# A change to a kernel

A Trainium2 kernel in Tile for eight cores. Each change is traced through the code before it is run; then its result is given, and at the end why.

## The inputs

From the reference program:

~~~python
kernel_name = 'mk_vit_tower_postln_d1_tok_img768_r4_d61e68'
~~~

The reference program's inputs, by name, type and shape, before any split over the cores:

~~~text
x: bfloat16 [64, 224, 224, 3]
L0_tok_W: bfloat16 [192, 768]
L0_tok_b: bfloat16 [192]
L0_tok_cls_token: bfloat16 [1, 1, 192]
L0_tok_pos_embed: bfloat16 [1, 197, 192]
L0_attn_w_in: bfloat16 [768, 192]
L0_attn_w_conv: bfloat16 [384, 1, 4]
L0_attn_w_xproj: bfloat16 [33, 384]
L0_attn_w_dt: bfloat16 [384, 1]
L0_attn_b_dt: bfloat16 [384]
L0_attn_a_log: bfloat16 [384, 16]
L0_attn_d_param: bfloat16 [384]
L0_attn_w_out: bfloat16 [192, 384]
L0_ffn_W_qkv: bfloat16 [576, 192]
L0_ffn_b_qkv: bfloat16 [576]
L0_ffn_W_gate: bfloat16 [8, 192]
L0_ffn_b_gate: bfloat16 [8]
L0_ffn_A: bfloat16 [8, 16, 192]
L0_ffn_B_lora: bfloat16 [8, 576, 16]
L0_ffn_W_proj: bfloat16 [192, 192]
L0_ffn_b_proj: bfloat16 [192]
~~~

## The kernel

This version passes the check below.

~~~python
from concourse import mybir
BF = mybir.dt.bfloat16
F32 = mybir.dt.float32
F16 = mybir.dt.float16
F32R = mybir.dt.float32r
AL = mybir.AluOpType
AF = mybir.ActivationFunctionType
AX = mybir.AxisListType
NIMG = 8
T = 197
TP = 198
KA, KB = 116, 82
SHIFT = 24.0
QS = (0, 98)
KW = (98, 99)
def input_shard_spec():
    return {"x": (("core_a", "core_b", "hbm"), None, None, None)}
def kernel(tc, ins, outs):
    nc = tc.nc
    out = outs[0]
    mm, tr = nc.tensor.matmul, nc.tensor.transpose
    V, S, G = nc.vector, nc.scalar, nc.gpsimd
    from contextlib import ExitStack
    with ExitStack() as st:
        cp = st.enter_context(tc.sbuf_pool(name="cp", bufs=1))
        wk = st.enter_context(tc.sbuf_pool(name="wk", bufs=2))
        w4 = st.enter_context(tc.sbuf_pool(name="w4", bufs=4))
        pu = st.enter_context(tc.psum_pool(name="pu", bufs=2))
        py = st.enter_context(tc.psum_pool(name="py", bufs=1))
        pm = st.enter_context(tc.psum_pool(name="pm", bufs=3))
        ld_cm = tc.sbuf_pool(name="ld", bufs=1)
        ld = ld_cm.__enter__()
        def psf(p, n):
            t = pm.tile([128, 512], F32, name="mm", tag="mm")
            return t[:p, :n]
        def psb(p, n):
            t = pm.tile([128, 1024], BF, name="mb", tag="mm")
            return t[:p, :n]
        def psh(p, n):
            t = pm.tile([128, 1024], F16, name="mh", tag="mm")
            return t[:p, :n]
        x = ins["x"]
        xts = {}
        def load_x(b):
            for h in range(2):
                t = wk.tile([98, 768], BF, name="xt", tag="xt", bufs=4)
                src = x[b, h * 112:(h + 1) * 112, :, :].rearrange("(i r) (j w) c -> i j r (w c)", r=16, w=16)
                for i in range(7):
                    nc.sync.dma_start(out=t[i * 14:(i + 1) * 14, :].rearrange("p (r q) -> p r q", r=16), in_=src[i])
                xts[b, h] = t
        wtok = ld.tile([96, 2, 768], BF, name="wtok")
        nc.sync.dma_start(out=wtok[:], in_=ins["L0_tok_W"].rearrange("(m p) k -> p m k", p=96))
        load_x(0)
        pos = ld.tile([99, 2, 192], BF, name="pos")
        for h in range(2):
            nc.gpsimd.dma_start(out=pos[:, h, :], in_=ins["L0_tok_pos_embed"][0, QS[h]:QS[h] + 99, :])
        tokb = ld.tile([96, 2], BF, name="tokb")
        nc.gpsimd.dma_start(out=tokb[:], in_=ins["L0_tok_b"].rearrange("(m p) -> p m", p=96))
        clsT = ld.tile([96, 2], BF, name="clsT")
        nc.gpsimd.dma_start(out=clsT[:], in_=ins["L0_tok_cls_token"][0, 0, :].rearrange("(m p) -> p m", p=96))
        win = ld.tile([128, 6, 192], BF, name="win")
        nc.sync.dma_start(out=win[:], in_=ins["L0_attn_w_in"].rearrange("(j p) k -> p j k", p=128))
        wcv = ld.tile([128, 3, 4], BF, name="wcv")
        nc.sync.dma_start(out=wcv[:], in_=ins["L0_attn_w_conv"].rearrange("(j p) o k -> p j (o k)", p=128))
        wxp = ld.tile([33, 384], BF, name="wxp")
        nc.sync.dma_start(out=wxp[:], in_=ins["L0_attn_w_xproj"][:, :])
        wdtb = ld.tile([128, 3], BF, name="wdtb")
        nc.sync.dma_start(out=wdtb[:], in_=ins["L0_attn_w_dt"].rearrange("(j p) o -> p (j o)", p=128))
        bdt = cp.tile([128, 3], BF, name="bdt")
        nc.sync.dma_start(out=bdt[:], in_=ins["L0_attn_b_dt"].rearrange("(j p) -> p j", p=128))
        alog = ld.tile([128, 3, 16], BF, name="alog")
        nc.sync.dma_start(out=alog[:], in_=ins["L0_attn_a_log"].rearrange("(j p) n -> p j n", p=128))
        dpar = ld.tile([128, 3], BF, name="dpar")
        nc.sync.dma_start(out=dpar[:], in_=ins["L0_attn_d_param"].rearrange("(j p) -> p j", p=128))
        load_x(1)
        wout = ld.tile([96, 2, 384], BF, name="wout")
        nc.sync.dma_start(out=wout[:], in_=ins["L0_attn_w_out"].rearrange("(m p) k -> p m k", p=96))
        wqkv = ld.tile([96, 6, 192], BF, name="wqkv")
        nc.sync.dma_start(out=wqkv[:], in_=ins["L0_ffn_W_qkv"].rearrange("(m p) k -> p m k", p=96))
        wg = ld.tile([8, 192], BF, name="wg")
        nc.sync.dma_start(out=wg[:], in_=ins["L0_ffn_W_gate"][:, :])
        la = ld.tile([128, 192], BF, name="la")
        nc.sync.dma_start(out=la[:], in_=ins["L0_ffn_A"].rearrange("n r d -> (n r) d"))
        lb = ld.tile([96, 6, 8, 16], BF, name="lb")
        for j in range(6):
            nc.sync.dma_start(out=lb[:, j], in_=ins["L0_ffn_B_lora"][:, j * 96:(j + 1) * 96, :].rearrange("n p r -> p n r"))
        wpj = ld.tile([96, 2, 192], BF, name="wpj")
        nc.sync.dma_start(out=wpj[:], in_=ins["L0_ffn_W_proj"].rearrange("(m p) k -> p m k", p=96))
        ones = ld.tile([128, 128], BF, name="ones")
        V.memset(ones[:], 1.0)
        ident = cp.tile([128, 128], BF, name="ident")
        G.affine_select(out=ident[:], in_=ones[:], pattern=[[-1, 128]], compare_op=AL.is_equal, fill=0.0, base=0, channel_multiplier=1)
        identf = cp.tile([128, 128], F32, name="identf")
        V.tensor_copy(identf[:], ident[:])
        identh = cp.tile([128, 128], F16, name="identh")
        V.tensor_copy(identh[:], ident[:])
        identr = cp.tile([128, 128], F32R, name="identr")
        V.tensor_copy(identr[:], ident[:])
        identc = cp.tile([128, 96], BF, name="identc")
        V.memset(identc[96:128], 0.0)
        V.tensor_copy(identc[:96], ident[:96, :96])
        mhalf = cp.tile([128, 2], F32, name="mhalf")
        V.memset(mhalf[:], -0.5)
        sht = cp.tile([128, 1], F32, name="sht")
        V.memset(sht[:], -SHIFT)
        wtr = ld.tile([96, 2, 768], BF, name="wtr")
        for m in range(2):
            eng = V if m == 0 else G
            eng.tensor_copy(wtr[:, m].rearrange("p (q c) -> p c q", c=3), wtok[:, m].rearrange("p (c q) -> p c q", c=3))
        wtT = cp.tile([128, 6, 192], BF, name="wtT")
        for g in range(2):
            ps = psb(128, 576)
            for kk in range(3):
                for m in range(2):
                    k = g * 3 + kk
                    tr(ps[:, kk * 192 + m * 96: kk * 192 + m * 96 + 96], wtr[:, m, k * 128:(k + 1) * 128], ident[:96, :96])
            S.copy(wtT[:, g * 3:(g + 1) * 3, :].rearrange("p a b -> p (a b)"), ps)
        posT = cp.tile([96, 2, T], F32, name="posT")
        ps = psb(96, 400).rearrange("p (m t) -> p m t", m=2)
        for m in range(2):
            for h in range(2):
                tr(ps[:, m, QS[h]:QS[h] + KW[h]], pos[:KW[h], h, m * 96:(m + 1) * 96], ident[:KW[h], :KW[h]])
        tokbf = cp.tile([96, 2], F32, name="tokbf")
        V.tensor_copy(tokbf[:], tokb[:])
        for m in range(2):
            V.tensor_scalar(posT[:, m, 1:], ps[:, m, 1:T], tokbf[:, m:m + 1], None, op0=AL.add)
            V.tensor_tensor(posT[:, m, 0:1], ps[:, m, 0:1], clsT[:, m:m + 1], op=AL.add)
        wcvf = ld.tile([128, 3, 4], F32, name="wcvf")
        V.tensor_copy(wcvf[:], wcv[:])
        dgC = cp.tile([128, 3, 4, 128], F32R, name="dgC")
        for j in range(3):
            for k in range(4):
                G.tensor_scalar(dgC[:, j, k, :], ident[:], wcvf[:, j, k:k + 1], 0.5, op0=AL.mult, op1=AL.mult)
        wiT = cp.tile([128, 2, 768], BF, name="wiT")
        G.memset(wiT[96:128], 0.0)
        for m in range(2):
            ps = psb(96, 768)
            for j in range(6):
                tr(ps[:, j * 128:(j + 1) * 128], win[:, j, m * 96:(m + 1) * 96], ident[:])
            S.copy(wiT[:96, m, 0:384], ps[:, 0:384])
            S.mul(wiT[:96, m, 384:768], ps[:, 384:768], 0.5)
        wdt = cp.tile([128, 3], F32, name="wdt")
        V.tensor_copy(wdt[:], wdtb[:])
        onesh = cp.tile([33, 128], F16, name="onesh")
        V.memset(onesh[:], 1.0)
        wxf = cp.tile([128, 3, 80], F32R, name="wxf")
        V.tensor_scalar(wxf[:], ones[:, 0:80].unsqueeze(1).to_broadcast([128, 3, 80]), 0.0, None, op0=AL.mult)
        ps = psb(128, 108).rearrange("p (j k) -> p j k", j=3)
        for j in range(3):
            tr(ps[:, j, :33], wxp[:, j * 128:(j + 1) * 128], ident[:33, :33])
        V.tensor_copy(wxf[:, :, 32:33], ps[:, :, 0:1])
        V.tensor_copy(wxf[:, :, 0:16], ps[:, :, 1:17])
        V.tensor_copy(wxf[:, :, 64:80], ps[:, :, 17:33])
        amat = cp.tile([128, 3, 16], F32, name="amat")
        S.activation(amat[:], alog[:], AF.Exp)
        V.tensor_scalar(amat[:], amat[:], -1.0, None, op0=AL.mult)
        dparf = cp.tile([128, 3], F32, name="dparf")
        V.tensor_copy(dparf[:], dpar[:])
        dgD = cp.tile([128, 3, 128], F32R, name="dgD")
        for j in range(3):
            V.tensor_scalar(dgD[:, j, :], ident[:], dparf[:, j:j + 1], None, op0=AL.mult)
        xT = [cp.tile([128, 6, 2, T], BF, name=f"xT{p}") for p in range(1)]
        ab = [cp.tile([128, 2, 4, TP], F32, name=f"ab{p}") for p in range(3)]
        h1T = [cp.tile([128, 2, T], F16, name=f"h1T{p}") for p in range(3)]
        for t in xT:
            G.memset(t[:, :, :, 0:1], 0.0)
        for t in ab:
            G.memset(t[:, :, :, 0:1], 0.0)
        for t in h1T:
            G.memset(t[96:128], 0.0)
            G.memset(t[96:97], 1.0)
        hhs = [cp.tile([128, 2, 2, TP], BF, name=f"hh{p}") for p in range(3)]
        hls = [cp.tile([128, 2, 2, TP], BF, name=f"hl{p}") for p in range(3)]
        for t in hhs + hls:
            G.memset(t[:, :, :, T:], 0.0)
            G.memset(t[96:128], 0.0)
        x0r = [cp.tile([128, 2, 4 + TP], F32R, name=f"x0r{p}") for p in range(2)]
        for t in x0r:
            V.tensor_scalar(t[:, :, 0:4], ones[:, 0:8].rearrange("p (a b) -> p a b", a=2), 0.0, None, op0=AL.mult)
        Mp = [[cp.tile([128, 16, k], F16, name=f"M{p}{k}") for k in (KA, KB)] for p in range(4)]
        dTp = [cp.tile([128, 4, 384], F16, name=f"dT{p}") for p in range(2)]
        for a, b in Mp:
            G.memset(a[96:128], 0.0)
            V.memset(b[64:128], 0.0)
        for t in dTp:
            G.memset(t[64:128], 0.0)
        W = {}
        PE, ACT, DVE, POOL = range(4)
        free_at = [0.0] * 4
        ends = {}
        banks = [0.0] * 3
        LAT = 130.0
        def B(eng, cost, after=None, al=0, fr=0, tag=None, lag=0.0):
            return (eng, cost, after, al, fr, tag, lag)
        class Stream:
            def __init__(self, gen, bonus=0.0):
                self.gen, self.bonus, self.prev, self.held = gen, bonus, (0.0, -1), 0
                self.spec = next(gen)
            def start(self):
                eng, cost, after, al, fr, tag, lag = self.spec
                t = free_at[eng]
                if after is None:
                    t = max(t, self.prev[0] + (LAT if self.prev[1] != eng else 60.0))
                else:
                    for k in after:
                        if k is None:
                            t = max(t, self.prev[0] + (LAT if self.prev[1] != eng else 60.0))
                        elif k not in ends:
                            return None
                        else:
                            e = ends[k]
                            t = max(t, e[0] + (LAT if e[1] != eng else 60.0))
                if al and not fr:
                    if not banks:
                        return None
                    t = max(t, min(banks) + LAT)
                elif al and not banks:
                    return None
                return t
            def go(self, t):
                eng, cost, after, al, fr, tag, lag = self.spec
                if al:
                    banks.remove(min(banks))
                end = t + cost
                free_at[eng] = end
                self.prev = (end, eng)
                if fr:
                    banks.append(end)
                if tag is not None:
                    ends[tag] = (end + lag, eng)
                self.spec = next(self.gen, None)
        def schedule(streams):
            while streams:
                best = None
                for q in streams:
                    t = q.start()
                    if t is not None and (best is None or t - q.bonus < best[0]):
                        best = (t - q.bonus, t, q)
                best[2].go(best[1])
                streams = [q for q in streams if q.spec is not None]
        def late_setup():
            yield B(ACT, 900, al=1, fr=1)
            woT = cp.tile([128, 3, 192], F32R, name="woT")
            ps = psb(128, 576).rearrange("p (j k) -> p j k", j=3)
            for j in range(3):
                for m in range(2):
                    tr(ps[:, j, m * 96:(m + 1) * 96], wout[:, m, j * 128:(j + 1) * 128], ident[:96, :96])
            S.copy(woT[:], ps)
            W["woT"] = woT
            yield B(ACT, 900, al=1, fr=1)
            wq = cp.tile([128, 2, 2, 12, 32], BF, name="wq")
            wv = cp.tile([128, 2, 12, 17], BF, name="wv")
            G.memset(wq[:], 0.0)
            G.memset(wv[:], 0.0)
            G.memset(wv[96:97, 1, :, 16:17], 1.0)
            blq = cp.tile([128, 2, 12, 32], BF, name="blq")
            blv = cp.tile([128, 12, 17], BF, name="blv")
            G.memset(blq[:], 0.0)
            G.memset(blv[:], 0.0)
            bq = ins["L0_ffn_b_qkv"]
            for i in range(2):
                nc.sync.dma_start(out=wq[96:97, 1, i, :, 0:16], in_=bq[i * 192:(i + 1) * 192].rearrange("(o h c) -> o h c", o=1, c=16))
            nc.sync.dma_start(out=wv[96:97, 1, :, 0:16], in_=bq[384:576].rearrange("(o h c) -> o h c", o=1, c=16))
            for i in range(3):
                ps = psb(96, 384).rearrange("p (m k) -> p m k", m=2)
                for m in range(2):
                    for jj in range(2):
                        tr(ps[:, m, jj * 96:(jj + 1) * 96], wqkv[:, i * 2 + jj, m * 96:(m + 1) * 96], ident[:96, :96])
                src = ps.rearrange("p m (h c) -> p m h c", c=16)
                if i < 2:
                    for m in range(2):
                        S.copy(wq[:96, m, i, :, 0:16], src[:, m])
                else:
                    for m in range(2):
                        S.copy(wv[:96, m, :, 0:16], src[:, m])
                ps = psb(128, 192)
                for jj in range(2):
                    tr(ps[:, jj * 96:(jj + 1) * 96], lb[:, i * 2 + jj].rearrange("p n r -> p (n r)"), ident[:96, :96])
                src = ps.rearrange("p (h c) -> p h c", c=16)
                dst = blq[:, i, :, 0:16] if i < 2 else blv[:, :, 0:16]
                S.mul(dst, src, 2.0)
                yield B(ACT, 900, al=1, fr=1)
            wga = cp.tile([128, 2, 136], BF, name="wga")
            G.memset(wga[96:128], 0.0)
            nc.sync.dma_start(out=wga[96:97, 1, 0:8], in_=ins["L0_ffn_b_gate"].rearrange("(o n) -> o n", o=1))
            ps = psb(96, 272).rearrange("p (m k) -> p m k", m=2)
            for m in range(2):
                tr(ps[:, m, 0:8], wg[:, m * 96:(m + 1) * 96], ident[:8, :8])
                tr(ps[:, m, 8:136], la[:, m * 96:(m + 1) * 96], ident[:])
            S.copy(wga[:96], ps)
            yield B(ACT, 900, al=1, fr=1)
            wpT = cp.tile([96, 2, 192], BF, name="wpT")
            ps = psb(96, 384).rearrange("p (m k) -> p m k", m=2)
            for m in range(2):
                for j in range(2):
                    tr(ps[:, m, j * 96:(j + 1) * 96], wpj[:, j, m * 96:(m + 1) * 96], ident[:96, :96])
            S.copy(wpT[:], ps)
            rI = cp.tile([128, 192], BF, name="rI")
            G.memset(rI[96:128], 0.0)
            G.memset(rI[:96, 0:96], 0.0)
            G.tensor_copy(rI[:96, 96:192], ident[:96, :96])
            nc.sync.dma_start(out=rI[96:97, :], in_=ins["L0_ffn_b_proj"].rearrange("(o n) -> o n", o=1))
            W.update(wq=wq, wv=wv, blq=blq, blv=blv, wga=wga, wpT=wpT, rI=rI)
            yield B(ACT, 900, al=1, fr=1)
        def fl(ap):
            return ap.rearrange("p b t -> p (b t)")
        def front(p, r):
            first = [("U", 24 * (p - 1))] if p > 0 else []
            if p > 2:
                first.append(("op", 2 * (p - 3) + 1))
            for bb in range(2):
                for h in range(2):
                    xt = xts[2 * p + bb, h]
                    yield B(PE, 300, after=first, al=1)
                    ps = psb(128, 588).rearrange("p (k t) -> p k t", k=6)
                    for k in range(6):
                        tr(ps[:, k, :], xt[:, k * 128:(k + 1) * 128], ident[:98, :98])
                    yield B(ACT, 541, fr=1)
                    S.copy(xT[0][:, :, bb, 1 + h * 98:1 + h * 98 + 98], ps)
            if p < 3:
                load_x(2 * p + 2)
                load_x(2 * p + 3)
            hh, hl = hhs[p % 3], hls[p % 3]
            r.update(hh=hh, hl=hl)
            hf, pss = [], []
            for m in range(2):
                yield B(PE, 1020, al=1)
                ps = psf(96, 394)
                for k in range(6):
                    mm(ps, wtT[:, k, m * 96:(m + 1) * 96], xT[0][:, k].rearrange("p b t -> p (b t)"), start=(k == 0), stop=(k == 5))
                yield B(DVE, 480, fr=1, tag=("hf", p, m))
                f = wk.tile([96, 2, T], F32, name="hf", tag="th", bufs=2)
                V.tensor_tensor(f[:], ps.rearrange("p (b t) -> p b t", b=2), posT[:, m:m + 1, :].to_broadcast([96, 2, T]), op=AL.add)
                yield B(ACT, 422)
                S.copy(hh[:96, m, :, 0:T], f[:])
                yield B(POOL, 883)
                G.tensor_tensor(hl[:96, m, :, 0:T], f[:], hh[:96, m, :, 0:T], op=AL.subtract)
            yield from mamba_in(p, r)
        def inproj(r, c):
            ps = psf(128, 2 * TP)
            i = 0
            for t in (r["hh"], r["hl"]):
                for m in range(2):
                    mm(ps, wiT[:, m, c * 128:(c + 1) * 128], fl(t[:, m]), start=(i == 0), stop=(i == 3))
                    i += 1
            return ps
        def zgate(p, r):
            r["zs"] = [None] * 3
            for j in range(3):
                yield B(PE, 670, after=[None, ("U", 24 * p)] + ([("yz", p - 1, j)] if p > 0 else []), al=1)
                ps = inproj(r, 3 + j)
                yield B(ACT, 381)
                th = wk.tile([128, 2 * TP], F32, name="tz", tag="tz", bufs=1)
                S.activation(th[:], ps, AF.Tanh)
                yield B(DVE, 480, fr=1, tag=("zs", p, j))
                zs = wk.tile([128, 2, TP], F32, name="zs", tag="zs", bufs=3)
                V.scalar_tensor_tensor(fl(zs[:]), th[:], 1.0, ps, op0=AL.add, op1=AL.mult)
                r["zs"][j] = zs
        def mamba_in(p, r):
            xs = [None] * 3
            for j in range(3):
                yield B(PE, 670, al=1)
                ps = inproj(r, j)
                yield B(ACT, 381, fr=1)
                S.copy(x0r[j % 2][:, :, 4:], ps.rearrange("p (b t) -> p b t", b=2))
                yield B(PE, 670, al=1)
                ps = psf(128, 2 * TP)
                for k in range(4):
                    mm(ps, dgC[:, j, k, :], x0r[j % 2][:, :, 1 + k:1 + k + TP], start=(k == 0), stop=(k == 3))
                yield B(ACT, 381, after=[None] + ([("Y", 24 * (p - 1) + 16)] if p > 0 and j == 2 and False else []))
                th = wk.tile([128, 2 * TP], F32, name="th", tag="th", bufs=2)
                S.activation(th[:], ps, AF.Tanh)
                yield B(DVE, 480, fr=1)
                xs[j] = wk.tile([128, 2, TP], F32R, name="xs", tag="xs", bufs=5)
                V.scalar_tensor_tensor(fl(xs[j][:]), th[:], 1.0, ps, op0=AL.add, op1=AL.mult)
            yield B(PE, 510, al=1)
            ps = psf(80, 2 * TP)
            for j in range(3):
                mm(ps, wxf[:, j, :], fl(xs[j][:]), start=(j == 0), stop=(j == 2))
            yield B(ACT, 381, fr=1, tag=("cbc", p), lag=6000.0)
            pj = wk.tile([80, 2, TP], F16, name="pj", tag="pj")
            S.copy(fl(pj[:]), ps)
            scr = nc.dram_tensor(f"cscr{p}", [2, 16, TP], F16)
            nc.sync.dma_start(out=scr[:, :, :].rearrange("b n t -> n b t"), in_=pj[64:80])
            cbcs = []
            for bb in range(2):
                cbc = wk.tile([128, 16, TP], F16, name="cbc", tag="cbc", bufs=4)
                nc.sync.dma_start(out=cbc[:].rearrange("p n t -> p (n t)"),
                                  in_=scr[bb:bb + 1].rearrange("o n t -> o (n t)").to_broadcast([128, 16 * TP]))
                cbcs.append(cbc)
            yield B(PE, 200, al=1)
            bps = psh(KA, 64).rearrange("p (i b n) -> p i b n", n=16, b=2)
            bT = wk.tile([KA, 2, 2, 16], F16, name="bT", tag="bT")
            for bb in range(2):
                tr(bps[:, 0, bb, :], pj[0:16, bb, 0:KA], identh[:16, :16])
                tr(bps[:KB, 1, bb, :], pj[0:16, bb, KA:TP], identh[:16, :16])
            yield B(DVE, 160, fr=1, tag=("bT", p))
            V.tensor_copy(bT[:, 0], bps[:, 0])
            V.tensor_copy(bT[:KB, 1], bps[:KB, 1])
            r["bT"] = bT
            yield B(PE, 170, al=1)
            ps = psf(128, 2 * TP)
            mm(ps, onesh[32:33, :], fl(pj[32:33]), start=True, stop=True)
            yield B(ACT, 4100, after=[None] + ([("exp", 12 * (p - 1) + 7)] if p > 0 else []), fr=1)
            dt = [wk.tile([128, 2, TP], F32, name="dt", tag="dt", bufs=4) for _ in range(3)]
            for j in range(3):
                S.activation(fl(dt[j][:]), ps, AF.Softplus, scale=wdt[:, j:j + 1], bias=bdt[:, j:j + 1])
            r["dt"] = dt
            yield B(DVE, 1450)
            dtx = wk.tile([128, 3, 2, TP], F16, name="dtx", tag="dtx", bufs=1)
            for j in range(3):
                V.tensor_tensor(fl(dtx[:, j]), fl(dt[j][:]), fl(xs[j][:]), op=AL.mult)
            dT = dTp[p % 2]
            for bb in range(2):
                for i, (o, k) in enumerate(((0, KA), (KA, KB))):
                    yield B(PE, 200, al=1)
                    ps = psh(k, 384)
                    for j in range(3):
                        tr(ps[:, j * 128:(j + 1) * 128], dtx[:, j, bb, o:o + k], identh[:])
                    yield B(ACT, 371, fr=1, tag=("dT", p, bb, i))
                    S.copy(dT[:k, 2 * bb + i, :], ps)
            r.update(xs=xs, cbc=cbcs, dT=dT)
        def diags(p, r):
            r["M"] = [[None] * 2 for _ in range(2)]
            for bb in range(2):
                for i, k in enumerate((KA, KB)):
                    yield B(POOL, 1800 if i == 0 else 1330, after=[None, ("bT", p)], tag=("M", p, bb, i))
                    bT = r["bT"]
                    Mt = Mp[(2 * p + bb) % 4][i]
                    G.affine_select(out=Mt[:k], in_=bT[:k, i, bb].unsqueeze(2).to_broadcast([k, 16, k]),
                                    pattern=[[0, 16], [-1, k]], compare_op=AL.is_equal, fill=0.0, base=0, channel_multiplier=1)
                    r["M"][bb][i] = Mt
        N = 96
        def dec(g):
            p, q = divmod(g, 24)
            j, q = divmod(q, 8)
            return p, j, q // 2, q % 2
        ub, hb, yb = {}, {}, {}
        def exps():
            for k in range(N // 2):
                p, j, nq, _ = dec(2 * k)
                for n in range(4):
                    yield B(ACT, 515, after=[None, ("dT", p, 0, 0)] + ([("scan", 2 * (k - 3) + 1)] if k > 2 else []), tag=("exp", k))
                    S.activation(ab[k % 3][:, :, n, 1:], res[p]["dt"][j][:, :, 1:], AF.Exp, scale=amat[:, j, 4 * nq + n:4 * nq + n + 1])
        def us():
            for g in range(N):
                p, j, nq, bb = dec(g)
                yield B(PE, 400, after=[("dT", p, 1, 1), ("M", p, bb, 1)] + ([("scan", g - 2)] if g > 1 else []), tag=("U", g))
                r = res[p]
                u = pu.tile([128, 1024], F32, name="u")
                MA, MB = r["M"][bb]
                la_ = r["dT"][:, bb * 2, j * 128:(j + 1) * 128]
                lb_ = r["dT"][:, bb * 2 + 1, j * 128:(j + 1) * 128]
                n0 = nq * 4
                uv = u[:, 0:4 * TP].rearrange("p (s t) -> p s t", t=TP)
                mm(uv[:, 0:3, 0:KA], la_, MA[:, n0:n0 + 3, :], start=True, stop=True)
                mm(uv[:, 3, 0:KA], la_, MA[:, n0 + 3, :], start=True, stop=True)
                mm(uv[:, 0:2, KA:], lb_, MB[:, n0:n0 + 2, :], start=True, stop=True)
                mm(uv[:, 2:4, KA:], lb_, MB[:, n0 + 2:n0 + 4, :], start=True, stop=True)
                ub[g] = u
        def scans():
            for g in range(N):
                yield B(DVE, 1700, after=[None, ("U", g), ("exp", g // 2)] + ([("Y", g - 4)] if g > 3 else []), tag=("scan", g))
                H = w4.tile([128, 4, TP], F32R, name="H", bufs=4)
                V.tensor_tensor_scan(H[:].rearrange("p s t -> p (s t)"), ab[(g // 2) % 3][:, g % 2].rearrange("p s t -> p (s t)"),
                                     ub.pop(g)[:, 0:4 * TP], 0.0, op0=AL.mult, op1=AL.add)
                hb[g] = H
        def mults():
            for g in range(N):
                p, j, nq, bb = dec(g)
                yield B(POOL, 1640, after=[None, ("scan", g), ("cbc", p)], tag=("mult", g))
                H = hb[g]
                G.tensor_tensor(H[:], H[:], res[p]["cbc"][bb][:, 4 * nq:4 * nq + 4, :], op=AL.mult)
        def ys():
            for g in range(N):
                p, j, nq, bb = dec(g)
                new = nq == 0 and bb == 0
                last = nq == 3 and bb == 1
                yield B(PE, 430 + 170 * new, after=[None, ("mult", g)], tag=("Y", g))
                H = hb.pop(g)
                if new:
                    yps = py.tile([128, 512], F32, name="yps")
                    mm(yps[:, :2 * TP], dgD[:, j, :], fl(res[p]["xs"][j][:]), start=True, stop=False)
                for s in range(4):
                    mm(yps[:, bb * TP:(bb + 1) * TP], identr[:], H[:, s, :], start=False, stop=(last and s == 3))
                if last:
                    yield B(DVE, 480, after=[None, ("zs", p, j)] + ([("op", 2 * p - 1), ("op", 2 * p - 2)] if p > 0 and j == 0 else []), tag=("yz", p, j))
                    if j == 0:
                        res[p]["yz"] = wk.tile([128, 3, 2, TP], F32R, name="yz", tag="yz", bufs=1)
                    V.tensor_tensor(fl(res[p]["yz"][:, j]), yps[:, :2 * TP], fl(res[p]["zs"][j][:]), op=AL.mult)
        def lnorm(ps, dst, box):
            yield B(ACT, 371, fr=1)
            hs = at.tile([99, 2, 192], F32, name="hs", tag="hs")
            dst = hs if dst is None else dst
            box.append(hs)
            S.copy(hs[:], ps)
            yield B(DVE, 900)
            stt = w4.tile([99, 2, 6], F32, name="stt")
            mv = w4.tile([99, 2, 2], F32, name="mv")
            rs = w4.tile([99, 2], F32, name="rs")
            for h in range(2):
                V.bn_stats(stt[:, h, :], hs[:, h, :])
            for h in range(2):
                V.bn_aggr(mv[:, h, :], stt[:, h, :])
            yield B(POOL, 950)
            G.tensor_scalar(rs[:], mv[:, :, 1], 1e-5, None, op0=AL.add)
            G.tensor_tensor(rs[:], rs[:], mhalf[:99], op=AL.pow)
            yield B(DVE, 580)
            for h in range(2):
                V.tensor_scalar(dst[:, h, :], hs[:, h, :], mv[:, h, 0:1], rs[:, h:h + 1], op0=AL.subtract, op1=AL.mult)
        def transp(src, dt_, idn):
            t = pm.tile([128, 512 if dt_ == F32 else 1024], dt_, name="mt", tag="mm")
            ps = t[:96, :400].rearrange("p (m t) -> p m t", m=2)
            for m in range(2):
                for h in range(2):
                    tr(ps[:, m, QS[h]:QS[h] + KW[h]], src[:KW[h], h, m * 96:(m + 1) * 96], idn[:KW[h], :KW[h]])
            return ps[:, :, :T]
        pools = {}
        def attn(b):
            nonlocal at
            p, bb = divmod(b, 2)
            yield B(PE, 1700, after=[("yz", p, 2), "setup"] + ([("send", b - 2)] if b > 1 else []), al=1, tag=("op", b))
            if at is None:
                ld_cm.__exit__(None, None, None)
                at = st.enter_context(tc.sbuf_pool(name="at", bufs=2, reuse_waits="tile"))
            r = res[p]
            yz = r["yz"]
            ps = psf(99, 384).rearrange("p (h e) -> p h e", h=2)
            for h in range(2):
                for j in range(3):
                    mm(ps[:, h, :], yz[:, j, bb, QS[h]:QS[h] + 99], W["woT"][:, j, :], start=(j == 0), stop=False)
                for m in range(2):
                    for i, t in enumerate((r["hh"], r["hl"])):
                        mm(ps[:, h, m * 96:(m + 1) * 96], t[:, m, bb, QS[h]:QS[h] + 99], ident[:, :96], start=False, stop=(m == 1 and i == 1))
            box = []
            yield from lnorm(ps, None, box)
            h1 = box[0]
            hT1 = h1T[b % 3]
            yield B(PE, 700, after=[None] + ([("proj", b - 3)] if b > 2 else []), al=1)
            ps = transp(h1, F32, identf)
            yield B(ACT, 379)
            S.copy(hT1[:96], ps)
            yield B(DVE, 480, fr=1)
            hL = at.tile([96, 2, T], F16, name="hL", tag="hL")
            V.tensor_tensor(hL[:], ps, hT1[:96], op=AL.subtract)
            yield B(PE, 400, al=1)
            ps = psf(99, 272).rearrange("p (h e) -> p h e", h=2)
            for h in range(2):
                for m in range(2):
                    mm(ps[:, h, :], hT1[:, m, QS[h]:QS[h] + 99], W["wga"][:, m, :], start=(m == 0), stop=False)
                for m in range(2):
                    mm(ps[:, h, 0:8], hL[:, m, QS[h]:QS[h] + 99], W["wga"][:96, m, 0:8], start=False, stop=(m == 1))
            yield B(ACT, 278, fr=1)
            gl = at.tile([99, 2, 136], F32, name="gl", tag="gl")
            S.copy(gl[:], ps)
            yield B(DVE, 370)
            mx = w4.tile([99, 2, 8], F32, name="mx")
            for h in range(2):
                V.max(mx[:, h, :], gl[:, h, 0:8])
            ex = w4.tile([99, 2, 8], F32, name="ex")
            V.tensor_tensor(ex[:], gl[:, :, 0:8], mx[:, :, 0:1].to_broadcast([99, 2, 8]), op=AL.subtract)
            yield B(ACT, 107)
            S.activation(ex[:], ex[:], AF.Exp)
            yield B(DVE, 1300)
            sm = w4.tile([99, 2, 1], F32, name="sm")
            mk = w4.tile([99, 2, 8], F32, name="mk")
            V.tensor_tensor(mk[:], gl[:, :, 0:8], mx[:, :, 1:2].to_broadcast([99, 2, 8]), op=AL.is_ge)
            V.reduce_sum(sm[:], ex[:], axis=AX.X)
            V.tensor_tensor(mk[:], mk[:], ex[:], op=AL.mult)
            V.reciprocal(sm[:], sm[:])
            V.tensor_tensor(mk[:], mk[:], sm[:].to_broadcast([99, 2, 8]), op=AL.mult)
            ad = at.tile([99, 2, 128], F16, name="ad", tag="ad")
            for h in range(2):
                V.tensor_tensor(ad[:, h].rearrange("p (n r) -> p n r", r=16), gl[:, h, 8:136].rearrange("p (n r) -> p n r", r=16),
                                mk[:, h, :].unsqueeze(2).to_broadcast([99, 8, 16]), op=AL.mult)
            yield B(PE, 110, al=1)
            ps = psh(128, 200)
            for h in range(2):
                tr(ps[:, QS[h]:QS[h] + KW[h]], ad[:KW[h], h, :], identh[:KW[h], :KW[h]])
            yield B(ACT, 215, fr=1, tag=("ad", b))
            adT = at.tile([128, T], F16, name="adT", tag="adT")
            S.copy(adT[:], ps[:, :T])
            yield B(PE, 550, al=1)
            ps = psf(99, 408).rearrange("p (h e) -> p h e", h=2)
            for h in range(2):
                for m in range(2):
                    mm(ps[:, h, :], hT1[:, m, QS[h]:QS[h] + 99], W["wv"][:, m].rearrange("p h c -> p (h c)"), start=(m == 0), stop=False)
                mm(ps[:, h, :], adT[:, QS[h]:QS[h] + 99], W["blv"][:].rearrange("p h c -> p (h c)"), start=False, stop=True)
            yield B(ACT, 391, fr=1)
            v = at.tile([99, 2, 12, 17], F16, name="v", tag="v")
            S.copy(v[:].rearrange("p h a c -> p h (a c)"), ps)
            qk = at.tile([128, 3, 2, T], F16, name="qk", tag="qk")
            on = at.tile([99, 2, 12, 16], F16, name="on", tag="on")
            for g in range(3):
                yield B(PE, 520, after=[("ad", b)], al=1)
                ps = psf(128, 394).rearrange("p (i t) -> p i t", i=2)
                for i in range(2):
                    for m in range(2):
                        mm(ps[:, i, :], W["wq"][:, m, i, 4 * g:4 * g + 4].rearrange("p h c -> p (h c)"), hT1[:, m, :], start=(m == 0), stop=False)
                    mm(ps[:, i, :], W["blq"][:, i, 4 * g:4 * g + 4].rearrange("p h c -> p (h c)"), adT[:], start=False, stop=True)
                yield B(ACT, 379, fr=1, tag=("qk", b, g))
                S.copy(qk[:, g], ps)
                P = w4.tile([99, 4, 2, T], BF, name="P", bufs=3)
                for jj in range(4):
                    yield B(PE, 180, after=[("qk", b, g)], al=1)
                    ps = psf(99, 394).rearrange("p (k t) -> p k t", k=2)
                    for kh in range(2):
                        mm(ps[:, kh, :], qk[32 * jj:32 * jj + 32, g, 1, QS[kh]:QS[kh] + 99], qk[32 * jj:32 * jj + 32, g, 0, :], start=True, stop=True)
                    yield B(ACT, 473, fr=1)
                    S.activation(P[:, jj], ps, AF.Exp, bias=sht[:99], scale=0.25)
                yield B(PE, 700, al=1)
                O = pm.tile([128, 512], F32, name="O", tag="mm")
                Ov = O[:99, :136].rearrange("p (h a c) -> p h a c", h=2, c=17)
                for jj in range(4):
                    for qh in range(2):
                        for kh in range(2):
                            mm(Ov[:, qh, jj, :], P[:KW[kh], jj, kh, QS[qh]:QS[qh] + 99], v[:KW[kh], kh, 4 * g + jj, :], start=(kh == 0), stop=(kh == 1))
                yield B(DVE, 450, fr=1)
                rl = w4.tile([99, 2, 4, 1], F32, name="rl")
                V.reciprocal(rl[:], Ov[:, :, :, 16:17])
                V.tensor_tensor(on[:, :, 4 * g:4 * g + 4, :], Ov[:, :, :, 0:16], rl[:].to_broadcast([99, 2, 4, 16]), op=AL.mult)
            yield B(PE, 180, al=1)
            ps = transp(on[:].rearrange("p h a c -> p h (a c)"), F16, identh)
            yield B(ACT, 379, fr=1)
            oT = at.tile([96, 2, T], F16, name="oT", tag="oT")
            S.copy(oT[:], ps)
            yield B(PE, 600, al=1, tag=("proj", b))
            ps = psf(99, 384).rearrange("p (h e) -> p h e", h=2)
            for h in range(2):
                mm(ps[:, h, :], hT1[:, 1, QS[h]:QS[h] + 99], W["rI"][:], start=True, stop=False)
                for m in range(2):
                    mm(ps[:, h, :], oT[:, m, QS[h]:QS[h] + 99], W["wpT"][:, m, :], start=False, stop=False)
                mm(ps[:, h, 0:96], hT1[:, 0, QS[h]:QS[h] + 99], identc[:], start=False, stop=True)
            mine = at.tile([99, 2, 192], BF, name="mine", tag="mine")
            yield from lnorm(ps, mine, [])
            yield B(POOL, 100, after=[None] + ([("send", b - 1)] if b else []), lag=1500.0, tag=("ready", b))
            every = at.tile([99, 8, 384], BF, name="every", tag="every", bufs=1)
            with tc.collective(replica_groups=[list(range(8))], shared_outs=[every[:]], sems=1) as cc:
                yield B(POOL, 150, after=[("ready", b)], lag=9000.0, tag=("send", b))
                (recv,) = cc.sems
                cc.remote_dma_broadcast_einops(every[:], mine[:].rearrange("p h e -> p (h e)"), remote_sem=recv, repeat="R p f -> S p R f")
                cc.wait_inc(recv, 16, acquire=[every[:]])
            ev = every[:].rearrange("p r (h e) -> p r h e", h=2)
            ov = out.rearrange("(r b) t e -> t r b e", b=8)
            for h in range(2):
                nc.sync.dma_start(out=ov[QS[h]:QS[h] + KW[h], :, b, :], in_=ev[:KW[h], :, h, :])
        at = None
        res = [dict() for _ in range(4)]
        def setup():
            yield from late_setup()
            ends["setup"] = (free_at[ACT], ACT)
        def chain(f):
            for p in range(4):
                yield from f(p, res[p])
        ET = mybir.EngineType
        with tc.manual_schedule(engines={ET.PE, ET.Activation, ET.DVE, ET.Pool}):
            schedule([Stream(scans(), 600.0), Stream(us(), 600.0), Stream(exps(), 200.0), Stream(mults(), 400.0), Stream(ys(), 300.0),
                      Stream(chain(front), 200.0), Stream(chain(zgate), 100.0), Stream(chain(diags), 100.0), Stream(setup(), -1500.0)]
                     + [Stream(attn(b), 0.0 - b) for b in range(8)])
~~~

## The check

Each version is built for the chip and then run in the instruction-level simulator with its race detector on. The run must end, and the outputs must be finite and agree with the reference within bounds. A version can fail by a data race, a semaphore race, a deadlock, NaN or inf, wrong values, a read of memory that it has not written, or a refusal by the build. The simulator fills memory that was never written with NaN and refuses most reads of bytes that still belong to an earlier tile. Tile gives a tile its slot at its first write; tiles of one tag take their slots in the order in which the code first writes them, while other ready work may be reordered; a deadlock over slots is found when the kernel is built.

## Change 1, to the kernel above

~~~diff
--- before.py
+++ after.py
@@ -190,9 +190,12 @@
         ends = {}
         banks = [0.0] * 3
         LAT = 130.0
+        WIN = 50.0
         def B(eng, cost, after=None, al=0, fr=0, tag=None, lag=0.0):
             return (eng, cost, after, al, fr, tag, lag)
         class Stream:
+            def __lt__(self, o):
+                return False
             def __init__(self, gen, bonus=0.0):
                 self.gen, self.bonus, self.prev, self.held = gen, bonus, (0.0, -1), 0
                 self.spec = next(gen)
@@ -231,11 +234,11 @@
                 self.spec = next(self.gen, None)
         def schedule(streams):
             while streams:
-                best = None
-                for q in streams:
-                    t = q.start()
-                    if t is not None and (best is None or t - q.bonus < best[0]):
-                        best = (t - q.bonus, t, q)
+                ready = [(q.start(), q) for q in streams]
+                ready = [(t, q) for t, q in ready if t is not None]
+                t0, q0 = min(ready, key=lambda v: v[0])
+                best = max((q.bonus, -t, q) for t, q in ready if t <= t0 + WIN and q.spec[0] == q0.spec[0])
+                best = (0, -best[1], best[2])
                 best[2].go(best[1])
                 streams = [q for q in streams if q.spec is not None]
         def late_setup():
@@ -440,7 +443,7 @@
             for k in range(N // 2):
                 p, j, nq, _ = dec(2 * k)
                 for n in range(4):
-                    yield B(ACT, 515, after=[None, ("dT", p, 0, 0)] + ([("scan", 2 * (k - 3) + 1)] if k > 2 else []), tag=("exp", k))
+                    yield B(ACT, 515, after=[None, ("dT", p, 0, 0)] + ([("scan", 2 * (k - 3) + 1)] if k > 2 else []), tag=("exp", k) if n == 3 else None)
                     S.activation(ab[k % 3][:, :, n, 1:], res[p]["dt"][j][:, :, 1:], AF.Exp, scale=amat[:, j, 4 * nq + n:4 * nq + n + 1])
         def us():
             for g in range(N):
@@ -519,7 +522,7 @@
         def attn(b):
             nonlocal at
             p, bb = divmod(b, 2)
-            yield B(PE, 1700, after=[("yz", p, 2), "setup"] + ([("send", b - 2)] if b > 1 else []), al=1, tag=("op", b))
+            yield B(PE, 1700, after=[("yz", p, 2), "setup"] + ([("sent", b - 2)] if b > 1 else []), al=1, tag=("op", b))
             if at is None:
                 ld_cm.__exit__(None, None, None)
                 at = st.enter_context(tc.sbuf_pool(name="at", bufs=2, reuse_waits="tile"))
@@ -640,6 +643,7 @@
                 (recv,) = cc.sems
                 cc.remote_dma_broadcast_einops(every[:], mine[:].rearrange("p h e -> p (h e)"), remote_sem=recv, repeat="R p f -> S p R f")
                 cc.wait_inc(recv, 16, acquire=[every[:]])
+                ends["sent", b] = (free_at[POOL], POOL)
             ev = every[:].rearrange("p r (h e) -> p r h e", h=2)
             ov = out.rearrange("(r b) t e -> t r b e", b=8)
             for h in range(2):
@@ -654,6 +658,6 @@
                 yield from f(p, res[p])
         ET = mybir.EngineType
         with tc.manual_schedule(engines={ET.PE, ET.Activation, ET.DVE, ET.Pool}):
-            schedule([Stream(scans(), 600.0), Stream(us(), 600.0), Stream(exps(), 200.0), Stream(mults(), 400.0), Stream(ys(), 300.0),
-                      Stream(chain(front), 200.0), Stream(chain(zgate), 100.0), Stream(chain(diags), 100.0), Stream(setup(), -1500.0)]
-                     + [Stream(attn(b), 0.0 - b) for b in range(8)])
+            schedule([Stream(scans(), 3), Stream(us(), 8), Stream(exps(), 2), Stream(mults(), 4), Stream(ys(), 3),
+                      Stream(chain(front), 9), Stream(chain(zgate), 5), Stream(chain(diags), 7), Stream(setup(), 6)]
+                     + [Stream(attn(b), 8 - 0.1 * b) for b in range(8)])
~~~

### Trace

1. The diff, in order.
   - `WIN = 50.0` and `__lt__` are host-side Python only.
   - `schedule`: the pick becomes the highest bonus among ready stages on the earliest stage's engine within 50 ns. This alters the trace order of every stream, and so every pool tag and single buffer.
   - `exps`: `("exp", k)` is published only at `n == 3` (touches `ab`, `dt`).
   - `attn`: the op stage waits on `("sent", b - 2)` instead of `("send", b - 2)` (tags of `at`, `h1T`).
   - `ends["sent", b]` is written in the collective body.
   - Bonuses are re-ranked: front 9, us and attn about 8, diags 7, setup 6, zgate 5, mults 4, scans and ys 3, exps 2.

2. Does the new picker run as Python? `max` compares `(q.bonus, -t, q)`. On equal bonus and time it tests `q > other`, which reflects to `__lt__` and returns False, so no TypeError arises. The filter always holds `q0`, so `max` is never empty. `best = (0, -best[1], best[2])` restores t, and `go(best[1])` receives it. `min` fails only if every `start()` is None; step 8 takes that up.

3. Exp tag. Trip k=0: four ACT stages write `ab[0][:, :, n, 1:]`, and `("exp", 0)` appears with n=3. `scan(0)` waits on it, so all four decay writes are traced before the scan reads `ab[0]`. Publishing at n=0 had left that to the time estimates. Middle, k=20: it waits on `scan(35)`, the last reader of `ab[2]` by k=17. Last, k=47: it waits on `scan(89)`. The buffer is not overwritten early.
   The Softplus stage waits on `("exp", 12 * (p - 1) + 7)`, now meaning all n of k=12(p-1)+7 are traced. `dt` has 4 slots: three for p-1 and one free. The second and third new tiles need `dt(p-1,0)` and `dt(p-1,1)` released, whose exps end at k=12(p-1)+3 and +7. That is the awaited tag, so ACT does not wait on its own later instruction.

4. The name `sent`: who writes it before the read? `go` sets `("send", b)` and then calls `next(gen)`, which runs the broadcast, `wait_inc` and `ends["sent", b] = (free_at[POOL], POOL)` in the same call. The tuple form matches `e[0], e[1]`. Only the 9000 ns lag is lost. `("ready", b)` still waits on `("send", b - 1)` with its lag, so two collective blocks are never open together and `every` (bufs=1) is written in order b=0..7.
   How many attn streams can live at once? Op b needs sent b-2, so one per parity, two in all. Tags `hs`, `gl`, `ad`, `v`, `qk`, `on`, `oT`, `mine` have two slots. `hs` is taken twice per image, but the first is consumed by `transp` before the second is written. `P` has 3 slots for two live tiles. These all fit.

5. `h1T[b % 3]` and `hhs[p % 3]`. h1T of b waits on `("proj", b - 3)`, good. Front 3 rewrites `hhs[0]` after `("op", 1)`; could op 1 be traced before op 0, so that op 0 reads image 6's activations? Both have the same `after`, engine and bank state, hence equal t, and bonuses 8 and 7.9. Op 0 wins. For later pairs, `("ready", b)` orders sends, so the even op is ready no later than the odd one. zgate 0 also reads hh; `("yz", 0, 2)`, which needs `("zs", 0, 2)`, precedes op 1. Closed.

6. Buffers keyed by p. `dTp[p % 2]` and `Mp` of p+2 are written only after front p+2 starts, which waits on `("U", 24 * (p + 1))`; `us` is sequential, so all U of p are already traced. `zs` (3) waits on `("yz", p - 1, j)`. `yz` (1) waits on both ops of p-1. `H` (4) waits on `Y g-4`, and `u` (2) on `scan g-2`. `yps` is reused only after its yz stage in the same generator. `cbc` (4) for p+2 needs mult 24p+23, while front p+2 starts after scan 24p+22 and reaches its cbc DMA many microseconds later.

7. The unguarded tag is `xs`, bufs=5, because its guard reads `and False`. xs(p+1,2) is the sixth live tile and needs Y(24p), the last reader of xs(p,0), traced first; otherwise DVE waits on a Y that needs a scan or mult behind it. Is that margin kept with scans and ys at 3, exps at 2 and front at 9?
   - Front p+1 starts after U(24p). Its chain to xs(p+1,2): 4×(300+541+260)=4.4 us, 2×(1020+480+422+883+520)=6.6 us, then 3×about 3.2 us, near 20 us before contention.
   - Y(24p) from U(24p): scan 1700, mult 1640 and latencies, at least about 3.7 us. For p=0, exp 0 adds at most about 2 us and no attn exists yet.
   - For p≥1, two attn streams outrank ys on PE and exps on ACT. But they start after yz(p-1,2), just before Y(24p); exp 12p needs scan 24p-5 and `("dT", p, 0, 0)` and is normally traced already. yz(p-1,0)'s op wait is past, since U(24p) implies Y(24p-6).
   - Can PE starve Y(24p) for over 10 us? Each rival is a serial stream that leaves PE for other engines between its stages, and `us` itself stalls when Y stalls. Starvation that long is unlikely, and the same contention slows front. The margin is an estimate, not a proof.

8. Bank deadlock in the model. `al` needs a free entry in `banks`, three in all. Every holder's next stage is unconditional except the Softplus stage, which holds one bank until exp 12(p-1)+7. That chain (scan, U, mult, Y up to 24(p-1)+5) takes no `mm` bank, and the other two remain for zgate and attn. `min(ready)` is therefore not empty. pm has three slots matching the three entries; setup takes one tile at a time in each step, under `al=1, fr=1`.

9. Setup now runs early (6 instead of -1500). Its sources sit in `ld`, which closes only at the first op, gated on `"setup"`. Tiles in `cp` are single and new. Its DMAs into `wq[96:97]` follow the `G.memset` in trace order, so the tile dependency orders them. No pool grew, so no space sum is needed.

10. Values: operands and each accumulation order inside one stage are untouched; `yps` and `O` are written by single streams in the same sequence. PE writes against ACT or DVE reads in one bank remain ordered by tile dependencies; the Trainium skill makes that bank × quadrant collision an error only if the two overlap in time.

11. Weighing. No certain fault was found. The riskiest point is the `xs` slot order in step 7, a possible deadlock, held off by front's long serial chain after `("U", 24 * (p - 1))`. The exp tag became stricter, and `sent` is written before its readers. The forecast is a pass.

Verdict before the run: it passes the check (chance of passing: 82 in 100).

### Result

The version passed the check.

## Why change 1 passed

A near version deadlocked:

~~~text
concourse.bass_interp.DeadlockException: Deadlock detected!
Tile dt_1744 (needed by I-1747, InstActivation from kernel.py::410) is waiting for a slot of tag 'dt' (without tag= or offset=, a tile's tag is its name) of pool 'wk' (bufs=4); all of that tag's slots are held by dt_1015, dt_1016, dt_1742, dt_1743.
Tile mm_1784 (needed by I-1785, InstMatmult from kernel.py::611) is waiting for a slot of tag 'mm' (without tag= or offset=, a tile's tag is its name) of pool 'pm' (bufs=3); all of that tag's slots are held by mm_1727, mm_1732, mm_1739.
If the tiles on a line above must be live at the same time, raise bufs= for their tag or give some of them another tag.
[cut]
~~~

From that version to this one:

~~~diff
--- before.py
+++ after.py
@@ -444,5 +444,5 @@
                 p, j, nq, _ = dec(2 * k)
                 for n in range(4):
-                    yield B(ACT, 515, after=[None, ("dT", p, 0, 0)] + ([("scan", 2 * (k - 3) + 1)] if k > 2 else []), tag=("exp", k))
+                    yield B(ACT, 515, after=[None, ("dT", p, 0, 0)] + ([("scan", 2 * (k - 3) + 1)] if k > 2 else []), tag=("exp", k) if n == 3 else None)
                     S.activation(ab[k % 3][:, :, n, 1:], res[p]["dt"][j][:, :, 1:], AF.Exp, scale=amat[:, j, 4 * nq + n:4 * nq + n + 1])
         def us():
~~~

The place that the message names is the `dt` ring: `tag="dt", bufs=4`. Image pair p-1 holds three tiles and the Softplus stage of p writes three more. New tile 1 takes the spare slot, tile 2 the slot of `dt(p-1,0)`, and tile 3 needs `dt(p-1,1)` released. The last readers of `dt(p-1,1)` are the four exps of k=12(p-1)+7, on ACT like Softplus.

The Softplus stage waits for `("exp", 12 * (p - 1) + 7)`. With `tag=("exp", k) if n == 3 else None` that key exists only once all four exps are traced, so every needed reader precedes Softplus in ACT's order.

The near version published the key at n=0. With front at bonus 9 and exps at 2, Softplus could be issued ahead of exps n=1..3. Its message fits: `dt_1744`, needed by an InstActivation, waits while `dt_1015`, `dt_1016` (likely j=1 and 2 of p-1) and `dt_1742`, `dt_1743` hold all four slots. The `mm` line is likely a consequence.

The original kernel also published at n=0. There exps and front both had bonus 200, exps never started later than Softplus, and ties went to the earlier stream through strict `<`.

The rule comes from code and message: a slot's releasing readers must not follow its waiter on one in-order engine.

On a chip. No chip run of this version is shown, and a pass in the simulator leaves that open.

The trace in hindsight. The forecast was right. Step 3 decided it: "That is the awaited tag, so ACT does not wait on its own later instruction", with tile 3 tied to k=12(p-1)+7. It named early publication only as an `ab` hazard, not as this `dt` deadlock.

Step 8 is false in "setup takes one tile at a time in each step": each of the three `for i in range(3)` trips makes two `psb` tiles under one `al=1, fr=1`. It is harmless, since the earlier copies are traced first.

Step 7's `xs` margin and step 6's `cbc` margin ("many microseconds later") rest on time estimates. The build settles both for this schedule: no slot deadlock. Neither is a second fault in the passing version. Step 7's 4.4 us for the four transpose stages is too long: for p > 0 their `after=first` holds no `None`, so in the model a PE stage does not wait for the ACT copy before it, and the four take about 2.6 us uncontended. The chain is then near 19 us, so the step's conclusion stands.

To carry over. When a change re-ranks a hand-written issue order, check that each key guarding a slot's reuse is published only after the last instruction that reads the old tile, above all when reader and waiter share one in-order engine.
